# Final combine phase rebuilt as a four-slot result pipeline with delayed adds, plus an earlier first square root

A Trainium2 kernel in raw Bass, reviewed for correctness before it was run.

## The reference

~~~python
import numpy as np
import jax
import jax.numpy as jnp
def _softmax(x, axis=-1):
    return jax.nn.softmax(x, axis=axis)
def _gelu(x):
    return jax.nn.gelu(x, approximate=True)
def _silu(x):
    return jax.nn.silu(x)
def _sigmoid(x):
    return jax.nn.sigmoid(x)
def _layernorm(x, axis=-1, eps=1e-05):
    m = jnp.mean(x, axis=axis, keepdims=True)
    v = jnp.var(x, axis=axis, keepdims=True)
    return (x - m) / jnp.sqrt(v + eps)
def _scatter_add(tgt, idx, src, axis=0):
    return tgt.at[idx].add(src)
def _segment_sum(src, seg, n):
    return jax.ops.segment_sum(src, seg, n)
kernel_name = 'mk_adj_ffn_d1_adj_r2_ae7d67'
def setup_inputs(seed: int=0):
    np.random.seed(seed)
    _w = jnp.asarray
    def _rec_inputs():
        import jax
        import jax.numpy as jnp
        _gk = jax.random.key(seed)
        x = -0.0002928 + 1 * jax.random.normal(jax.random.fold_in(_gk, 1), (16, 512, 128), jnp.float32)
        _a = jax.random.bernoulli(jax.random.fold_in(_gk, 2), 0.00390625, (16, 512, 512))
        _a = jnp.logical_or(_a, jnp.swapaxes(_a, -1, -2))
        _a = jnp.logical_or(_a, jnp.eye(512, dtype=bool))
        adj = _a.astype(jnp.int32)
        return (x, adj)
    x, adj = _rec_inputs()
    def _L0_gnn_setup():
        import jax, jax.numpy as jnp
        import numpy as np
        key = jax.random.key(seed)
        k1, k2, k3, k4 = jax.random.split(key, 4)
        B, N, F, U = (8, 1024, 128, 128)
        x = jax.random.normal(k1, (B, N, F), dtype=jnp.float32)
        adj = jax.random.randint(k2, (B, N, N), 0, 2, dtype=jnp.int32)
        W_msg = jax.random.normal(k3, (F, U), dtype=jnp.float32) / np.sqrt(F)
        W_upd = jax.random.normal(k4, (F, U), dtype=jnp.float32) / np.sqrt(F)
        bias = jnp.zeros((U,), dtype=jnp.float32)
        return {'x': x, 'adj': adj, 'W_msg': W_msg, 'W_upd': W_upd, 'bias': bias}
    _L0_gnn_all = _L0_gnn_setup()
    _L0_gnn_in = {k: v for k, v in _L0_gnn_all.items() if k in ('W_msg', 'W_upd', 'bias')}
    del _L0_gnn_all
    def _L0_ffn_setup():
        import jax, jax.numpy as jnp
        import numpy as np
        TOP_K = 2
        LN_EPS = 1e-05
        key = jax.random.key(seed)
        ks = jax.random.split(key, 8)
        B, S, D, E, H = (16, 512, 128, 8, 512)
        x = jax.random.normal(ks[0], (B, S, D), dtype=jnp.float32)
        Wr = jax.random.normal(ks[1], (D, E), dtype=jnp.float32) * 0.1
        br = jnp.zeros((E,), dtype=jnp.float32)
        ln_g = jnp.ones((E, D), dtype=jnp.float32)
        ln_b = jnp.zeros((E, D), dtype=jnp.float32)
        W1 = jax.random.normal(ks[2], (E, D, H), dtype=jnp.float32) * (1.0 / np.sqrt(D))
        b1 = jnp.zeros((E, H), dtype=jnp.float32)
        W2 = jax.random.normal(ks[3], (E, H, D), dtype=jnp.float32) * (1.0 / np.sqrt(H))
        b2 = jnp.zeros((E, D), dtype=jnp.float32)
        return {'x': x, 'Wr': Wr, 'br': br, 'ln_g': ln_g, 'ln_b': ln_b, 'W1': W1, 'b1': b1, 'W2': W2, 'b2': b2}
    _L0_ffn_all = _L0_ffn_setup()
    _L0_ffn_in = {k: v for k, v in _L0_ffn_all.items() if k in ('Wr', 'br', 'ln_g', 'ln_b', 'W1', 'b1', 'W2', 'b2')}
    del _L0_ffn_all
    return {'x': x, 'adj': adj, 'L0_gnn_W_msg': _L0_gnn_in['W_msg'], 'L0_gnn_W_upd': _L0_gnn_in['W_upd'], 'L0_gnn_bias': _L0_gnn_in['bias'], 'L0_ffn_Wr': _L0_ffn_in['Wr'], 'L0_ffn_br': _L0_ffn_in['br'], 'L0_ffn_ln_g': _L0_ffn_in['ln_g'], 'L0_ffn_ln_b': _L0_ffn_in['ln_b'], 'L0_ffn_W1': _L0_ffn_in['W1'], 'L0_ffn_b1': _L0_ffn_in['b1'], 'L0_ffn_W2': _L0_ffn_in['W2'], 'L0_ffn_b2': _L0_ffn_in['b2']}
def reference(x, adj, L0_gnn_W_msg, L0_gnn_W_upd, L0_gnn_bias, L0_ffn_Wr, L0_ffn_br, L0_ffn_ln_g, L0_ffn_ln_b, L0_ffn_W1, L0_ffn_b1, L0_ffn_W2, L0_ffn_b2):
    import jax
    import jax.numpy as jnp
    def _L0_gnn_ref(x, adj, W_msg, W_upd, bias):
        import jax, jax.numpy as jnp
        import numpy as np
        a = adj.astype(x.dtype)
        h = jnp.einsum('bnf,fu->bnu', x, W_msg)
        msg_sum = jnp.einsum('bij,biu->bju', a, h)
        deg = jnp.sum(a, axis=1)
        messages = jnp.where(deg[..., None] > 0, msg_sum / jnp.maximum(deg, 1.0)[..., None], 0.0)
        out = jnp.einsum('bnf,fu->bnu', x, W_upd) + messages + bias
        return jax.nn.relu(out)
    def _L0_ffn_ref(x, Wr, br, ln_g, ln_b, W1, b1, W2, b2):
        import jax, jax.numpy as jnp
        import numpy as np
        TOP_K = 2
        LN_EPS = 1e-05
        B, S, D = x.shape
        N = B * S
        xt = x.reshape(N, D)
        logits = xt @ Wr + br
        probs = jax.nn.softmax(logits, axis=-1)
        top_p, top_idx = jax.lax.top_k(probs, TOP_K)
        weights = top_p / top_p.sum(axis=-1, keepdims=True)
        mu = xt.mean(axis=-1, keepdims=True)
        var = ((xt - mu) ** 2).mean(axis=-1, keepdims=True)
        xn = (xt - mu) * jax.lax.rsqrt(var + LN_EPS)
        xe = xn[None, :, :] * ln_g[:, None, :] + ln_b[:, None, :]
        h = jax.nn.gelu(jnp.einsum('end,edh->enh', xe, W1) + b1[:, None, :], approximate=False)
        y = jnp.einsum('enh,ehd->end', h, W2) + b2[:, None, :]
        y_tok = jnp.transpose(y, (1, 0, 2))
        sel = jnp.take_along_axis(y_tok, top_idx[:, :, None], axis=1)
        out = (weights[:, :, None] * sel).sum(axis=1)
        return out.reshape(B, S, D)
    x = x + _L0_gnn_ref(_layernorm(x, axis=-1), adj, L0_gnn_W_msg, L0_gnn_W_upd, L0_gnn_bias)
    x = x + _L0_ffn_ref(_layernorm(x, axis=-1), L0_ffn_Wr, L0_ffn_br, L0_ffn_ln_g, L0_ffn_ln_b, L0_ffn_W1, L0_ffn_b1, L0_ffn_W2, L0_ffn_b2)
    return x
_drawn_inputs = setup_inputs
def setup_inputs(seed=0):
    import zlib
    import numpy as np
    out = dict(_drawn_inputs(seed))
    spreads = {'L0_gnn_bias': (0.0, 0.1),
     'L0_ffn_br': (0.0, 0.1),
     'L0_ffn_ln_g': (1.0, 0.2),
     'L0_ffn_ln_b': (0.0, 0.1),
     'L0_ffn_b1': (0.0, 0.1),
     'L0_ffn_b2': (0.0, 0.1)}
    factors = {}
    for name, (base, spread) in spreads.items():
        noise = np.random.default_rng([zlib.crc32(name.encode()), seed]).standard_normal(out[name].shape)
        drawn = base * np.exp(spread * noise) if base else spread * noise
        out[name] = jnp.asarray(drawn.astype(out[name].dtype))
    for name, factor in factors.items():
        out[name] = (out[name] * factor).astype(out[name].dtype)
    return out
~~~

## The kernel before

This version passed the check below.

Parts that the change does not touch are left out, as marked.

~~~python
import concourse.bass as bass
from concourse import mybir
from contextlib import ExitStack
def graph_then_experts_kernel(nc, x, adj, W_msg, W_upd, bias, Wr, br, ln_g, ln_b, W1, b1, W2, b2, out):
    fp32, fp16, i32, u32 = mybir.dt.float32, mybir.dt.float16, mybir.dt.int32, mybir.dt.uint32
    ALU = mybir.AluOpType
    ACT = mybir.ActivationFunctionType
    AX = mybir.AxisListType.X
    P = 128
    B, N, D = x.shape
    E, _, HID = W1.shape
    K = 2
    T = N // P
    C = HID // P
    NODES = B * N
    H = B // 2
    Q = 2 * T
    ROWS = 512
    SUB = ROWS // P
    REGION = NODES + ROWS
    TILES = K * NODES // ROWS + E - 1
    SPARE = E * REGION
    RW = D + 1
    NOWHERE = 1 << 20
    EPS = 1e-5
    WSCALE = 64.0
    FAR = 3e38
    rows = nc.dram_tensor("expert_rows", [SPARE + ROWS, RW], fp32, kind="Internal").ap()
    results = nc.dram_tensor("expert_results", [K * NODES, D], fp32, kind="Internal").ap()
    ctx = ExitStack()
    with ctx:
        def sb(name, shape, dt=fp32):
            return ctx.enter_context(nc.sbuf_tensor(name, shape, dt))
        def pb(name, shape, dt=fp32):
            return ctx.enter_context(nc.psum_tensor(name, shape, dt))
        def sem(name):
            return ctx.enter_context(nc.semaphore(name))
# ... lines 38 to 124 left out
        t_expert = sb("t_expert", [1, TILES])
        t_row = sb("t_row", [1, TILES])
        tile_expert = sb("tile_expert", [1, TILES], i32)
        tile_row = sb("tile_row", [1, TILES], i32)
        W1_raw = [adj_int[i][:, :, :].bitcast(fp32) for i in range(2)]
        W2_raw = [adj16[i // 2][i % 2][:, :, :].rearrange("p t n -> p (t n)").bitcast(fp32).rearrange("p (a d) -> p a d", d=D)
                  for i in range(4)]
        tin = [sb(f"tin{q}", [P, SUB, RW]) for q in range(2)]
        result_row = sb("result_row", [P, TILES, SUB], u32)
        tin16 = [tin[q][:, :, :].bitcast(fp16) for q in range(2)]
        tT = [sb(f"tT{q}", [D, 2, ROWS], fp16) for q in range(2)]
        gel = [adj_int[q][:, :, :].bitcast(fp32) for q in range(2)]
        gelh, gell = [adj16[q][0] for q in range(2)], [adj16[q][1] for q in range(2)]
        y = [sb(f"y{q}", [P, SUB, D]) for q in range(2)]
        send_to = [sb(f"send_to{q}", [P, SUB], u32) for q in range(2)]
        weight = sb("weight", [P, K, B * T])
        ex = sb("ex", [P, B * T])
        ex1 = sb("ex1", [P, B * T])
        yk = [gel[q][:, 0:K, :].rearrange("p k (t d) -> p k t d", t=T) for q in range(2)]
        second = [gel[q][:, K, :].rearrange("p (t d) -> p t d", t=T) for q in range(2)]
        first = sb("first", [P, T, D])
        total = [gel[q][:, K + 1, :].rearrange("p (t d) -> p t d", t=T) for q in range(2)]
        bank = [pb(f"bank{i}", [P, 512]) for i in range(8)]
        ps_sum, ps_msg = bank[0:2], bank[2:4]
        ps_upd, ps_xnT, ps_rowT, ps_small = bank[4:8]
        ps_logit = ps_small[:, 0:Q * E]
        ps_rank = ps_small[:, Q * E:2 * Q * E]
        ps_placed = ps_small[:, 2 * Q * E:2 * Q * E + E]
        ps_deg = ps_small[:, 256:256 + Q]
        ps_hb = ps_small[:, 288:288 + E * C]
        ps_h = [bank[c][:, :] for c in range(C)]
        ps_tT = [bank[4 + q][:, :].bitcast(fp16) for q in range(2)]
        ps_y = bank[6:8]
        names = """x_in0 x_in1 adj_in0 adj_in1 const_in gains_in w1_in w2_in
            const_id0 const_id const_id16 wr_high wr_low bias_high bias_low const_tri0 const_tri const_pool const_dve
            bnA levelA gap_sqA dvarA sdA rsA shiftA xn xnT_ps xnT msg_ps upd_ps msg_high msg_low upd adj16
            sum_ps degm degr degw summed x2 bnB levelB gap_sqB dvarB sdB rsB half_out dvar2 sd2 rs2 rsBoth row32 row_high row_low
            rowT_ps rowT row_copied0 row_copied1 logit_ps lg0 lg lg2 member rank_ps pos picked dest free_row
            top1 hit1 key1 chosen1 onehot1 top2 hit2 key2 chosen2 onehot2 scattered0 scattered1
            gbT_ps gain offset b1T hb_ps h_bias w1h w1l w2h w2l
            cnt over ntile prod tile_end jump past texp t_expert moved t_row0 t_row1 table free_int
            pads held
            tin0 tin1 tT_ps tT result_row h_ps gel gelh gell y_ps y sent0 sent1
            ex ex1 wt0 weight yk0 yk1 second first total stored0 stored1""".split()
        s = {n: sem(n) for n in names}
        const_loads = [(Wm_sb[:, :], W_msg), (Wu_sb[:, :], W_upd),
                       (bias_row[:, :], bias.rearrange("(a n) -> a n", a=1)), (Wr_sb[:, :], Wr),
                       (br_all[:, :], br.rearrange("(a n) -> a n", a=1).broadcast_to([P, E]))]
        gain_loads = [(gb_rows[0:E, :], ln_g), (gb_rows[E:2 * E, :], ln_b),
                      (b1_rows[:, :], b1.rearrange("e (c p) -> (e c) p", p=P)),
                      (b2_all[:, :, :], b2.rearrange("(a e) d -> a e d", a=1).broadcast_to([P, E, D]))]
        block = ctx.enter_context(nc.Block())
        def pair_steps(eng, step):
            for n in range(4):
                step(n, n % 2)
            with eng.Fori(4, H - 1, 2) as n:
                step(n, 0)
                step(n + 1, 1)
            for n in (H, H + 1, H + 2):
                step(n, n % 2)
        def tile_steps(eng, step):
            for n in range(4):
                step(n, n % 2)
            with eng.Fori(4, TILES - 2, 2) as n:
                step(n, 0)
                step(n + 1, 1)
            for n in (TILES - 1, TILES, TILES + 1):
                step(n, n % 2)
        def has(n, lag, count=H):
            return not isinstance(n, int) or 0 <= n - lag < count
        def later(n, least):
            return not isinstance(n, int) or n >= least
        def loaded(eng, name, n, q, each=16):
            eng.wait_ge(s[f"{name}{q}"], each * (n // 2 + 1) if isinstance(n, int) else (n - q) * (each // 2) + each)
        def scattered(p, q):
            return 16 * K * Q * (p // 2) if isinstance(p, int) else 8 * K * Q * (p - q)
        def at(n):
            return slice(n, n + 1) if isinstance(n, int) else bass.ds(n, 1)
        def pair_of(p):
            return slice(2 * p, 2 * p + 2) if isinstance(p, int) else bass.ds(2 * p, 2)
        def pair_x2(p, g=None):
            part = slice(0, Q) if g is None else slice(g * T, (g + 1) * T)
            return x2[:, at(p), part, :].rearrange("p o t d -> p (o t) d")
        def block_x2(p, t):
            return x2[:, at(p), t, :].rearrange("p o d -> p (o d)")
        def graph(tensor, b):
            return tensor[at(b)]
        @block.sync
        def _(sp):
            def step(n, q):
                if has(n, 0):
                    if later(n, 2):
                        sp.wait_ge(s["dvarA"], n - 1)
                    sp.dma_start(x2[:, at(n), :, :].rearrange("p o t d -> p (o t) d"),
                                 x[pair_of(n)].rearrange("g (t p) d -> p (g t) d", p=P)).then_inc(s[f"x_in{q}"], 16)
                    for g in range(2):
                        if later(n, 1):
                            sp.wait_ge(s["adj16"], 2 * n + g - 1)
                        sp.dma_start(adj_int[g][:, :, :], adj[at(2 * n + g)].rearrange("o (t p) n -> p (o t) n", p=P))\
                            .then_inc(s[f"adj_in{g}"], 16)
                if has(n, 3):
                    sp.wait_ge(s["row_low"], 2 * (n - 3) + 2)
                    sp.dma_start(row[1 - q][:, 1, :, 0:D], row[1 - q][:, 0, :, 0:D]).then_inc(s[f"row_copied{1 - q}"], 16)
            pair_steps(sp, step)
            sp.dma_start(*gain_loads[3]).then_inc(s["gains_in"], 16)
            sp.wait_ge(s["adj16"], B)
            for i in range(2):
                sp.dma_start(W1_raw[i], W1.rearrange("e d h -> d e h")[:, 4 * i:4 * i + 4, :]).then_inc(s["w1_in"], 16)
# ... lines 233 to 243 left out
            for q in range(2):
                sp.wait_ge(s[f"scattered{q}"], 16 * K * Q * (H // 2))
            sp.wait_ge(s["table"], 1)
            def load_tile(t, q):
                start = sp.value_load(tile_row[0:1, at(t)], min_val=0, max_val=SPARE)
                if later(t, 2):
                    sp.wait_ge(s["tT_ps"], t - 1)
                    sp.wait_ge(s["result_row"], t - 1)
                sp.dma_start(tin[q][:, :, :], rows[bass.ds(start, ROWS), :].rearrange("(s p) w -> p s w", p=P)).then_inc(s[f"tin{q}"], 16)
            load_tile(0, 0)
            load_tile(1, 1)
            with sp.Fori(2, TILES - 2, 2) as t:
                load_tile(t, 0)
                load_tile(t + 1, 1)
            load_tile(TILES - 1, 0)
            for q in range(2):
                sp.wait_ge(s[f"sent{q}"], 16 * SUB * ((TILES + 1 - q) // 2))
            by_graph = results.rearrange("(k b t p) d -> b k p t d", k=K, b=B, p=P)
            def load_results(b, q):
                if later(b, 2):
                    sp.wait_ge(s["first"], b - 1)
                    sp.wait_ge(s["second"], b - 1)
                for k in range(K):
                    sp.dma_start(yk[q][:, k, :, :], graph(by_graph, b)[:, k].rearrange("o p t d -> p (o t) d")).then_inc(s[f"yk{q}"], 16)
            load_results(0, 0)
            load_results(1, 1)
            with sp.Fori(2, B - 1, 2) as b:
                load_results(b, 0)
                load_results(b + 1, 1)
        @block.gpsimd
        def _(pool):
            pool.memset(ident[:, :], 0.0).then_inc(s["const_id0"], 1)
            pool.wait_ge(s["const_id0"], 1)
            pool.affine_select(out=ident[:, :], in_=ident[:, :], compare_op=ALU.not_equal, fill=1.0,
                               base=0, pattern=[[-1, P]], channel_multiplier=1).then_inc(s["const_id"], 1)
            pool.wait_ge(s["const_id"], 1)
            pool.tensor_copy(ident16[:, :], ident[:, :]).then_inc(s["const_id16"], 1)
            pool.memset(earlier[:, :], 0.0).then_inc(s["const_tri0"], 1)
            pool.wait_ge(s["const_tri0"], 1)
            pool.affine_select(out=earlier[:, :], in_=earlier[:, :], compare_op=ALU.is_ge, fill=1.0,
                               base=0, pattern=[[-1, P]], channel_multiplier=1).then_inc(s["const_tri"], 1)
            pool.memset(ones16[:, :], 1.0)
            pool.memset(upto[:, :, :], 0.0).then_inc(s["const_tri0"], 1)
            pool.wait_ge(s["const_tri0"], 2)
            pool.affine_select(out=upto[:, :, :], in_=upto[:, :, :], compare_op=ALU.is_gt, fill=1.0,
                               base=0, pattern=[[-1, E], [1, E]], channel_multiplier=0)
            pool.iota(expert_no[:, :, :], pattern=[[0, Q], [1, E]], base=0, channel_multiplier=0,
# ... lines 291 to 303 left out
            def hold(before):
                if later(before, 1):
                    pool.wait_ge(s["held"], before)
                pool.tensor_tensor(held[:, :], ones16[:, 0:1], ones16[:, 0:1], ALU.mult).then_inc(s["held"], 1)
            def scatter(n, q):
                if not has(n, 3):
                    return
                p, q = n - 3, 1 - q
                pool.wait_ge(s["dest"], p + 1)
                loaded(pool, "row_copied", p, q)
                hold(p)
                for k in range(K):
# ... lines 316 to 331 left out
        def _(pe):
# ... lines 333 to 395 left out
            def neighbours(p, g, q):
                pe.wait_ge(s["msg_low"], 2 * p + g + 1)
                pe.wait_ge(s["adj16"], 2 * p + g + 1)
                if later(p, 1):
                    pe.wait_ge(s["summed"], p)
# ... lines 401 to 406 left out
            def degrees(p, q):
# ... lines 408 to 412 left out
                last.then_inc(s["sum_ps"], 1)
            def step(n, q):
                for g in range(2):
                    if has(n, 3):
# ... lines 417 to 465 left out
            def hidden(t, q, e):
                pe.wait_ge(s["tT"], t + 1)
                for c in range(C):
                    if c % 2 == 0 and later(t, 1):
                        pe.wait_ge(s["gel"], 2 * t + c // 2 - 1)
                    w = bass.ds(e * HID + c * P, P)
                    high, low = tT[q][:, 0, :], tT[q][:, 1, :]
# ... lines 473 to 500 left out
        def _(act):
# ... lines 502 to 504 left out
            act.mul(gain[:, :], ps_rowT[:, 0:E], WSCALE).then_inc(s["gain"], 1)
            act.activation(offset[:, :], ps_rowT[:, E:2 * E], ACT.Copy).then_inc(s["offset"], 1)
            act.activation(b1T[:, :], ps_rowT[:, 2 * E:2 * E + E * C], ACT.Copy).then_inc(s["b1T"], 1)
            act.wait_ge(s["const_pool"], 1)
            act.wait_ge(s["gain"], 1)
# ... lines 510 to 523 left out
            def turned_nodes(p, g):
                act.wait_ge(s["xnT_ps"], 2 * p + g + 1)
                if g == 0 and later(p, 1):
                    act.wait_ge(s["upd_ps"], 2 * p)
                act.activation(xnT[:, g * N:(g + 1) * N], ps_xnT[:, :], ACT.Copy).then_inc(s["xnT"], 1)
            def convert(p, g, q):
                act.wait_ge(s[f"adj_in{g}"], 16 * (p + 1))
                if later(p, 2):
                    act.wait_ge(s["sum_ps"], p - 1)
                act.activation(adj16[q][g][:, :, :], adj_int[g][:, :, :], ACT.Copy).then_inc(s["adj16"], 1)
            def root(p, w):
                act.wait_ge(s[f"dvar{w}"], p + 1)
                if later(p, 1):
                    act.wait_ge(s[f"rs{w}"], p)
                act.activation(sd[w][:, :], dvar[w][:, :], ACT.Sqrt, scale=1.0 / D, bias=eps_col[:, :]).then_inc(s[f"sd{w}"], 1)
            def root2(p, q):
                act.wait_ge(s["dvar2"], p + 1)
                act.activation(sd2[q][:, :], dvar2[:, :], ACT.Sqrt, scale=1.0 / D, bias=eps_col[:, :]).then_inc(s["sd2"], 1)
            def high_messages(p, g, q):
                part = slice(g * T, (g + 1) * T)
                act.wait_ge(s["msg_ps"], 2 * p + g + 1)
                act.activation(msgh[q][:, part, :], ps_msg[g][:, :].rearrange("p (t d) -> p t d", t=T), ACT.Copy)\
                   .then_inc(s["msg_high"], 1)
            def updates(p, g, q):
                part = slice(g * T, (g + 1) * T)
                act.wait_ge(s["upd_ps"], 2 * p + g + 1)
                if g == 0 and later(p, 2):
                    act.wait_ge(s["summed"], p - 1)
                act.activation(upd[q][:, part, :], ps_upd[:, :].rearrange("p (t d) -> p t d", t=T), ACT.Copy).then_inc(s["upd"], 1)
            def high_rows(p, q):
                for g in range(2):
                    part = slice(g * T, (g + 1) * T)
                    act.wait_ge(s["row32"], 2 * p + g + 1)
                    if g == 0 and later(p, 2):
                        act.wait_ge(s[f"scattered{q}"], scattered(p, q))
                    act.activation(row16[q][:, part, 0:D], row32[:, part, :], ACT.Copy).then_inc(s["row_high"], 1)
            def step(n, q):
                if has(n, 1):
                    nodes(n - 1, 0)
                if has(n, 3):
                    turned_rows(n - 3, 0)
                if has(n, 1):
                    nodes(n - 1, 1)
                    turned_nodes(n - 1, 0)
                if has(n, 3):
                    turned_rows(n - 3, 1)
                if has(n, 1):
                    turned_nodes(n - 1, 1)
                if has(n, 0):
                    convert(n, 0, q)
                if has(n, 1):
                    high_messages(n - 1, 0, 1 - q)
                    high_messages(n - 1, 1, 1 - q)
                if has(n, 2):
                    root(n - 2, "B")
                if has(n, 1):
                    updates(n - 1, 0, 1 - q)
                if has(n, 2):
                    root2(n - 2, q)
                if has(n, 1):
                    updates(n - 1, 1, 1 - q)
                if has(n, 0):
                    convert(n, 1, q)
                    root(n, "A")
                if has(n, 2):
                    high_rows(n - 2, q)
            pair_steps(act, step)
            act.wait_ge(s["w1_in"], 32)
            for e in range(E):
                last = act.activation(W1h[:, e * HID:(e + 1) * HID], W1_raw[e // 4][:, e % 4, :], ACT.Copy, scale=gain[:, e:e + 1])
            last.then_inc(s["w1h"], 1)
            act.wait_ge(s["w2_in"], 64)
            for i in range(4):
                last = act.mul(W2h[:, i * 2 * HID:(i + 1) * 2 * HID], W2_raw[i][:, :, :].rearrange("p a d -> p (a d)"), WSCALE)
            last.then_inc(s["w2h"], 1)
            act.wait_ge(s["member"], H)
            act.activation(ex[:, :], margin[:, :, :].rearrange("p b t -> p (b t)"), ACT.Exp).then_inc(s["ex"], 1)
            act.wait_ge(s["h_bias"], 1)
            act.wait_ge(s["table"], 1)
            def turned(t, q):
                act.wait_ge(s["tT_ps"], t + 1)
                if later(t, 2):
                    act.wait_ge(s["h_ps"], C * (t - 1))
                act.activation(tT[q][:, :, :].rearrange("p a r -> p (a r)"), ps_tT[q], ACT.Copy).then_inc(s["tT"], 1)
            def gelu(t, q):
                e = act.value_load(tile_expert[0:1, at(t)], min_val=0, max_val=E - 1)
                for c in range(C):
                    act.wait_ge(s["h_ps"], C * t + c + 1)
                    if c % 2 == 0 and later(t, 2):
                        act.wait_ge(s["gell"], 2 * (t - 2) + c // 2 + 1)
                    last = act.activation(gel[q][:, c, :], ps_h[c], ACT.Gelu, bias=h_bias[:, bass.ds(e * C + c, 1)],
                                          scale=1.0 / WSCALE)
                    if c % 2:
                        last.then_inc(s["gel"], 1)
            def tile_step(n, q):
                if has(n, -1, TILES):
                    turned(n + 1, 1 - q)
                if has(n, 0, TILES):
                    gelu(n, q)
            turned(0, 0)
            tile_steps(act, tile_step)
            act.wait_ge(s["weight"], 1)
            def weighted_second(b, q):
                loaded(act, "yk", b, q, 16 * K)
                if later(b, 2):
                    act.wait_ge(s["total"], b - 1)
                for t in range(T):
                    last = act.activation(second[q][:, t, :], yk[q][:, 1, t, :], ACT.Copy, scale=weight[:, 1, at(b * T + t)])
                last.then_inc(s["second"], 1)
            def store(b, q):
                act.wait_ge(s["total"], b + 1)
                act.dma_start(graph(out, b).rearrange("o (t p) d -> p (o t) d", p=P), total[q][:, :, :]).then_inc(s[f"stored{q}"], 16)
            def pair(b):
                weighted_second(b + 1, 1)
                store(b, 0)
                weighted_second(b + 2, 0)
                store(b + 1, 1)
            weighted_second(0, 0)
            pair(0)
            with act.Fori(2, B - 3, 2) as b:
                pair(b)
            weighted_second(B - 1, 1)
            store(B - 2, 0)
            store(B - 1, 1)
            for q in range(2):
                act.wait_ge(s[f"stored{q}"], 16 * (B // 2))
        @block.vector
        def _(dve):
            dve.wait_ge(s["const_pool"], 1)
            dve.wait_ge(s["const_in"], 16 * (3 + len(const_loads)))
            dve.tensor_copy(Wrh[:, :], Wr_sb[:, :]).then_inc(s["wr_high"], 1)
            dve.tensor_copy(bias_h[:, :], bias_row[:, :]).then_inc(s["bias_high"], 1)
            dve.wait_ge(s["wr_high"], 1)
            dve.tensor_tensor(Wrl[:, :], Wr_sb[:, :], Wrh[:, :], ALU.subtract).then_inc(s["wr_low"], 1)
            dve.wait_ge(s["bias_high"], 1)
            dve.tensor_tensor(bias_l[:, :], bias_row[:, :], bias_h[:, :], ALU.subtract).then_inc(s["bias_low"], 1)
            def wide(a, n=E):
                return a.unsqueeze(2).to_broadcast([P, Q, n])
            def block_stats(p, w, q, blocks):
                dve.wait_ge(s["bias_low"], 1)
                if w == "B":
                    dve.wait_ge(s["x2"], 2 * p + 2)
                else:
                    loaded(dve, "x_in", p, q)
                for t in blocks:
                    last = dve.bn_stats(stats[w][:, t, :], block_x2(p, t))
                last.then_inc(s[f"bn{w}"], 1)
            def both_halves(p, w, waits):
                dve.wait_ge(s[f"bn{w}"], waits)
                dve.tensor_tensor(gap[w][:, :], stats[w][:, :, 1], stats[w][:, :, 4], ALU.subtract)
                dve.tensor_tensor(spread[w][:, :], stats[w][:, :, 2], stats[w][:, :, 5], ALU.add)
                dve.tensor_tensor(mean2[w][:, :], stats[w][:, :, 1], stats[w][:, :, 4], ALU.add).then_inc(s[f"level{w}"], 1)
            def gap_square(p, w):
                dve.wait_ge(s[f"level{w}"], p + 1)
                dve.scalar_tensor_tensor(gap_sq[w][:, :], gap[w][:, :], D / 4.0, gap[w][:, :], ALU.mult, ALU.mult)\
                   .then_inc(s[f"gap_sq{w}"], 1)
            def variance(p, w):
                dve.wait_ge(s[f"gap_sq{w}"], p + 1)
                dve.tensor_tensor(dvar[w][:, :], gap_sq[w][:, :], spread[w][:, :], ALU.add).then_inc(s[f"dvar{w}"], 1)
            def inverse(p, w):
                dve.wait_ge(s[f"sd{w}"], p + 1)
                dve.reciprocal(rs[w][:, :], sd[w][:, :]).then_inc(s[f"rs{w}"], 1)
            def shift(p):
                dve.wait_ge(s["rsA"], p + 1)
                dve.scalar_tensor_tensor(shiftA[:, :], mean2["A"][:, :], -0.5, rs["A"][:, :], ALU.mult, ALU.mult)\
                   .then_inc(s["shiftA"], 1)
            def low_rows(p, g, q):
# ... lines 691 to 703 left out
            def degree_weight(p):
                dve.wait_ge(s["degr"], p + 1)
                dve.scalar_tensor_tensor(degw[:, :], ps_deg[:, :], 0.0, degr[:, :], ALU.is_gt, ALU.mult).then_inc(s["degw"], 1)
            def add_messages(p, q):
                dve.wait_ge(s["degw"], p + 1)
# ... lines 709 to 748 left out
            def members(p):
                dve.tensor_tensor(margin[:, at(p), :].rearrange("p o t -> p (o t)"), top[:, 1, :], top[:, 0, :], ALU.subtract)
                dve.wait_ge(s["onehot2"], p + 1)
                dve.tensor_tensor(member[:, :, :], onehot[:, 0, :, :], onehot[:, 1, :, :], ALU.add).then_inc(s["member"], 1)
            def low_messages(p, g, q):
                part = slice(g * T, (g + 1) * T)
# ... lines 755 to 757 left out
            def inner_a(p):
                dve.wait_ge(s["rsB"], p + 1)
                dve.tensor_tensor(half_out[:, :], dvar["B"][:, :], rs["B"][:, :], ALU.mult).then_inc(s["half_out"], 1)
            def inner_b(p):
                dve.wait_ge(s["half_out"], p + 1)
                dve.tensor_tensor(dvar2[:, :], half_out[:, :], rs["B"][:, :], ALU.mult).then_inc(s["dvar2"], 1)
            def places(p):
                dve.wait_ge(s["rank_ps"], p + 1)
                dve.tensor_tensor(pos[:, :, :], ps_rank[:, :].rearrange("p (t e) -> p t e", t=Q),
                                  free_row[:, :].unsqueeze(1).to_broadcast([P, Q, E]), ALU.add).then_inc(s["pos"], 1)
            def pick(p):
                dve.wait_ge(s["pos"], p + 1)
                dve.tensor_tensor(free_row[:, :], free_row[:, :], ps_placed[:, :], ALU.add).then_inc(s["free_row"], 1)
                dve.tensor_tensor(picked[:, :, :, :], onehot[:, :, :, :],
                                  pos[:, :, :].unsqueeze(1).to_broadcast([P, K, Q, E]), ALU.mult).then_inc(s["picked"], 1)
            def destinations(p, q):
                dve.wait_ge(s["picked"], p + 1)
                with nc.allow_low_precision(reason="summed in float32: one whole number under 2 ** 24, and zeros"):
                    dve.tensor_reduce(dest[q][:, :, :], picked[:, :, :, :], AX, ALU.add).then_inc(s["dest"], 1)
            def rows_a(p, q):
                dve.wait_ge(s["sd2"], p + 1)
                dve.reciprocal(rs2[:, :], sd2[q][:, :]).then_inc(s["rs2"], 1)
                dve.tensor_scalar(meanB[:, :], mean2["B"][:, :], 0.5, None, ALU.mult)
            def rows_b(p):
                dve.wait_ge(s["rs2"], p + 1)
                dve.tensor_tensor(rsBoth[:, :], rs["B"][:, :], rs2[:, :], ALU.mult).then_inc(s["rsBoth"], 1)
            def rows_c(p):
                dve.wait_ge(s["rsBoth"], p + 1)
                for g in range(2):
# ... lines 787 to 789 left out
                    last.then_inc(s["row32"], 1)
            def step(n, q):
                ahead, first, second, third = has(n, 0), has(n, 1), has(n, 2), has(n, 3)
                if first:
# ... lines 794 to 889 left out
            dve.wait_ge(s["over"], 1)
            dve.tensor_reduce(ntile[:, :], over[:, :, :], AX, ALU.add).then_inc(s["ntile"], 1)
            dve.wait_ge(s["ntile"], 1)
            dve.tensor_tensor(prod[:, :, :], ntile[:, :].unsqueeze(1).to_broadcast([1, E, E]), upto[:, :, :], ALU.mult)\
               .then_inc(s["prod"], 1)
            dve.tensor_scalar(jump[:, :], ntile[:, :], -float(ROWS), float(REGION), ALU.mult, ALU.add).then_inc(s["jump"], 1)
            dve.wait_ge(s["prod"], 1)
            dve.tensor_reduce(tile_end[:, :], prod[:, :, :], AX, ALU.add).then_inc(s["tile_end"], 1)
            dve.wait_ge(s["tile_end"], 1)
            dve.tensor_tensor(past[:, :, :], tile_no[:, :, :], tile_end[:, :].unsqueeze(1).to_broadcast([1, TILES, E]), ALU.is_ge)\
               .then_inc(s["past"], 1)
            dve.wait_ge(s["past"], 1)
            dve.wait_ge(s["jump"], 1)
            dve.tensor_reduce(t_expert[:, :], past[:, :, :], AX, ALU.add).then_inc(s["t_expert"], 1)
            dve.tensor_tensor(moved[:, :, :], past[:, :, :], jump[:, :].unsqueeze(1).to_broadcast([1, TILES, E]), ALU.mult)\
               .then_inc(s["moved"], 1)
            dve.wait_ge(s["moved"], 1)
            dve.tensor_reduce(t_row[:, :], moved[:, :, :], AX, ALU.add).then_inc(s["t_row0"], 1)
            dve.wait_ge(s["t_row0"], 1)
            dve.scalar_tensor_tensor(t_row[:, :], tile_no[:, :, 0], float(ROWS), t_row[:, :], ALU.mult, ALU.add)\
# ... lines 910 to 914 left out
            for e in range(E):
                last = dve.scalar_tensor_tensor(W1l[:, e * HID:(e + 1) * HID], W1_raw[e // 4][:, e % 4, :], gain[:, e:e + 1],
                                                W1h[:, e * HID:(e + 1) * HID], ALU.mult, ALU.subtract)
            last.then_inc(s["w1l"], 1)
            dve.wait_ge(s["w2h"], 1)
            for i in range(4):
                part = slice(i * 2 * HID, (i + 1) * 2 * HID)
                last = dve.scalar_tensor_tensor(W2l[:, part], W2_raw[i][:, :, :].rearrange("p a d -> p (a d)"), WSCALE, W2h[:, part],
                                                ALU.mult, ALU.subtract)
            last.then_inc(s["w2l"], 1)
            dve.wait_ge(s["hb_ps"], 1)
            dve.wait_ge(s["b1T"], 1)
            dve.tensor_tensor(h_bias[:, :], ps_hb[:, :], b1T[:, :], ALU.add).then_inc(s["h_bias"], 1)
            dve.wait_ge(s["ex"], 1)
            dve.tensor_scalar(ex1[:, :], ex[:, :], 1.0, None, ALU.add).then_inc(s["ex1"], 1)
            dve.wait_ge(s["ex1"], 1)
            dve.reciprocal(weight[:, 0, :], ex1[:, :]).then_inc(s["wt0"], 1)
            dve.wait_ge(s["wt0"], 1)
            dve.tensor_tensor(weight[:, 1, :], weight[:, 0, :], ex[:, :], ALU.mult).then_inc(s["weight"], 1)
            def note(t, q):
                loaded(dve, "tin", t, q)
                dve.tensor_copy(result_row[:, at(t), :].rearrange("p o u -> p (o u)"),
                                tin[q][:, :, D:RW].bitcast(u32).rearrange("p u a -> p (u a)")).then_inc(s["result_row"], 1)
            def split(t, q):
                for half in range(2):
                    part = slice(half * (C // 2), (half + 1) * (C // 2))
                    dve.wait_ge(s["gel"], 2 * t + half + 1)
                    dve.tensor_copy(gelh[q][:, part, :], gel[q][:, part, :]).then_inc(s["gelh"], 1)
                    dve.wait_ge(s["gelh"], 2 * t + half + 1)
                    dve.tensor_tensor(gell[q][:, part, :], gel[q][:, part, :], gelh[q][:, part, :], ALU.subtract)\
                       .then_inc(s["gell"], 1)
            def finish(t, q):
                e = dve.value_load(tile_expert[0:1, at(t)], min_val=0, max_val=E - 1)
                dve.wait_ge(s["y_ps"], t + 1)
                if later(t, 2):
                    dve.wait_ge(s[f"sent{q}"], 16 * SUB * (t // 2) if isinstance(t, int) else 8 * SUB * (t - q))
                dve.tensor_copy(send_to[q][:, :], result_row[:, at(t), :].rearrange("p o u -> p (o u)"))
                dve.scalar_tensor_tensor(y[q][:, :, :], ps_y[q][:, 0:SUB * D].rearrange("p (u d) -> p u d", u=SUB), 1.0 / WSCALE,
                                         b2_all[:, bass.ds(e, 1), :].to_broadcast([P, SUB, D]), ALU.mult, ALU.add)\
                   .then_inc(s["y"], 1)
            def tile_step(n, q):
                if has(n, 2, TILES):
                    finish(n - 2, q)
                if has(n, -1, TILES):
                    note(n + 1, 1 - q)
                if has(n, 0, TILES):
                    split(n, q)
            dve.wait_ge(s["gains_in"], 16)
            note(0, 0)
            tile_steps(dve, tile_step)
            x2_blocks = x2[:, :, :, :].rearrange("p h t d -> p (h t) d")
            def combine(b, q):
                loaded(dve, "yk", b, q, 16 * K)
                dve.wait_ge(s["weight"], 1)
                if later(b, 1):
                    dve.wait_ge(s["total"], b)
                for t in range(T):
                    last = dve.scalar_tensor_tensor(first[:, t, :], yk[q][:, 0, t, :], weight[:, 0, at(b * T + t)], x2_blocks[:, at(b * T + t), :].rearrange("p o d -> p (o d)"),
                                                    ALU.mult, ALU.add)
                last.then_inc(s["first"], 1)
                dve.wait_ge(s["first"], b + 1)
                dve.wait_ge(s["second"], b + 1)
                if later(b, 2):
                    dve.wait_ge(s[f"stored{q}"], 16 * (b // 2) if isinstance(b, int) else 8 * (b - q))
                dve.tensor_tensor(total[q][:, :, :], first[:, :, :], second[q][:, :, :], ALU.add).then_inc(s["total"], 1)
            combine(0, 0)
            combine(1, 1)
            with dve.Fori(2, B - 1, 2) as b:
                combine(b, 0)
                combine(b + 1, 1)
_INS = ["x", "adj", "L0_gnn_W_msg", "L0_gnn_W_upd", "L0_gnn_bias", "L0_ffn_Wr", "L0_ffn_br", "L0_ffn_ln_g", "L0_ffn_ln_b",
        "L0_ffn_W1", "L0_ffn_b1", "L0_ffn_W2", "L0_ffn_b2"]
def kernel(**inputs):
    import numpy as _np
    import concourse.bacc as _bacc
    from concourse import mybir as _mybir
    from concourse.bass_utils import run_bass_kernel_spmd as _run
    nc = _bacc.Bacc("TRN2", target_bir_lowering=False, num_devices=1)
    arrays, args = {}, []
    for name in _INS:
        a = _np.ascontiguousarray(inputs[name])
        arrays[f"in_{name}_dram"] = a
        args.append(nc.dram_tensor(f"in_{name}_dram", a.shape, _mybir.dt.from_np(a.dtype), kind="ExternalInput").ap())
    args.append(nc.dram_tensor("out_dram", (16, 512, 128), _mybir.dt.float32, kind="ExternalOutput").ap())
    graph_then_experts_kernel(nc, *args)
    r = _run(nc, [arrays], core_ids=[0])
    return r.results[0]["out_dram"]
~~~

## The change

The last phase reads both expert results of each graph, weights them, adds the residual and stores the output. The change gives the result loads four slots in the idle `adj16` memory, so the sync queue can run up to four graphs ahead. It double-buffers `first`, `second` and `total` inside `gel`, and runs the final add one graph behind the weighted first term so that VectorE does not stall on ScalarE. It also issues the first graph pair's square root before the adjacency conversions, so the first normalisation can start sooner.

~~~diff
--- before.py
+++ after.py
@@ -139,12 +139,13 @@
         send_to = [sb(f"send_to{q}", [P, SUB], u32) for q in range(2)]
         weight = sb("weight", [P, K, B * T])
         ex = sb("ex", [P, B * T])
         ex1 = sb("ex1", [P, B * T])
-        yk = [gel[q][:, 0:K, :].rearrange("p k (t d) -> p k t d", t=T) for q in range(2)]
-        second = [gel[q][:, K, :].rearrange("p (t d) -> p t d", t=T) for q in range(2)]
-        first = sb("first", [P, T, D])
-        total = [gel[q][:, K + 1, :].rearrange("p (t d) -> p t d", t=T) for q in range(2)]
+        yk = [adj16[i // 2][i % 2][:, :, :].rearrange("p t n -> p (t n)").bitcast(fp32).rearrange("p (k t d) -> p k t d", k=K, t=T)
+              for i in range(4)]
+        second = [gel[q][:, 0, :].rearrange("p (t d) -> p t d", t=T) for q in range(2)]
+        first = [gel[q][:, 2, :].rearrange("p (t d) -> p t d", t=T) for q in range(2)]
+        total = [gel[q][:, 1, :].rearrange("p (t d) -> p t d", t=T) for q in range(2)]
         bank = [pb(f"bank{i}", [P, 512]) for i in range(8)]
         ps_sum, ps_msg = bank[0:2], bank[2:4]
         ps_upd, ps_xnT, ps_rowT, ps_small = bank[4:8]
         ps_logit = ps_small[:, 0:Q * E]
@@ -164,9 +165,9 @@
             gbT_ps gain offset b1T hb_ps h_bias w1h w1l w2h w2l
             cnt over ntile prod tile_end jump past texp t_expert moved t_row0 t_row1 table free_int
             pads held
             tin0 tin1 tT_ps tT result_row h_ps gel gelh gell y_ps y sent0 sent1
-            ex ex1 wt0 weight yk0 yk1 second first total stored0 stored1""".split()
+            ex ex1 wt0 weight yk0 yk1 yk2 yk3 second first total stored0 stored1""".split()
         s = {n: sem(n) for n in names}
         const_loads = [(Wm_sb[:, :], W_msg), (Wu_sb[:, :], W_upd),
                        (bias_row[:, :], bias.rearrange("(a n) -> a n", a=1)), (Wr_sb[:, :], Wr),
                        (br_all[:, :], br.rearrange("(a n) -> a n", a=1).broadcast_to([P, E]))]
@@ -189,16 +190,24 @@
                 step(n, 0)
                 step(n + 1, 1)
             for n in (TILES - 1, TILES, TILES + 1):
                 step(n, n % 2)
+        def graph_steps(eng, step):
+            for b in range(4):
+                step(b, b)
+            with eng.Fori(4, B - 3, 4) as b:
+                for i in range(4):
+                    step(b + i, i)
         def has(n, lag, count=H):
             return not isinstance(n, int) or 0 <= n - lag < count
         def later(n, least):
             return not isinstance(n, int) or n >= least
         def loaded(eng, name, n, q, each=16):
             eng.wait_ge(s[f"{name}{q}"], each * (n // 2 + 1) if isinstance(n, int) else (n - q) * (each // 2) + each)
         def scattered(p, q):
             return 16 * K * Q * (p // 2) if isinstance(p, int) else 8 * K * Q * (p - q)
+        def results_in(eng, b, i):
+            eng.wait_ge(s[f"yk{i}"], 16 * K * (b // 4 + 1) if isinstance(b, int) else (b - i) * (4 * K) + 16 * K)
         def at(n):
             return slice(n, n + 1) if isinstance(n, int) else bass.ds(n, 1)
         def pair_of(p):
             return slice(2 * p, 2 * p + 2) if isinstance(p, int) else bass.ds(2 * p, 2)
@@ -258,19 +267,14 @@
             load_tile(TILES - 1, 0)
             for q in range(2):
                 sp.wait_ge(s[f"sent{q}"], 16 * SUB * ((TILES + 1 - q) // 2))
             by_graph = results.rearrange("(k b t p) d -> b k p t d", k=K, b=B, p=P)
-            def load_results(b, q):
-                if later(b, 2):
-                    sp.wait_ge(s["first"], b - 1)
-                    sp.wait_ge(s["second"], b - 1)
+            def load_results(b, i):
+                if later(b, 4):
+                    sp.wait_ge(s["total"], b - 3)
                 for k in range(K):
-                    sp.dma_start(yk[q][:, k, :, :], graph(by_graph, b)[:, k].rearrange("o p t d -> p (o t) d")).then_inc(s[f"yk{q}"], 16)
-            load_results(0, 0)
-            load_results(1, 1)
-            with sp.Fori(2, B - 1, 2) as b:
-                load_results(b, 0)
-                load_results(b + 1, 1)
+                    sp.dma_start(yk[i][:, k, :, :], graph(by_graph, b)[:, k].rearrange("o p t d -> p (o t) d")).then_inc(s[f"yk{i}"], 16)
+            graph_steps(sp, load_results)
         @block.gpsimd
         def _(pool):
             pool.memset(ident[:, :], 0.0).then_inc(s["const_id0"], 1)
             pool.wait_ge(s["const_id0"], 1)
@@ -568,8 +572,10 @@
                 if has(n, 3):
                     turned_rows(n - 3, 1)
                 if has(n, 1):
                     turned_nodes(n - 1, 1)
+                if isinstance(n, int) and n == 0:
+                    root(n, "A")
                 if has(n, 0):
                     convert(n, 0, q)
                 if has(n, 1):
                     high_messages(n - 1, 0, 1 - q)
@@ -583,8 +589,9 @@
                 if has(n, 1):
                     updates(n - 1, 1, 1 - q)
                 if has(n, 0):
                     convert(n, 1, q)
+                if has(n, 0) and later(n, 1):
                     root(n, "A")
                 if has(n, 2):
                     high_rows(n - 2, q)
             pair_steps(act, step)
@@ -622,30 +629,22 @@
                     gelu(n, q)
             turned(0, 0)
             tile_steps(act, tile_step)
             act.wait_ge(s["weight"], 1)
-            def weighted_second(b, q):
-                loaded(act, "yk", b, q, 16 * K)
+            def store(b, q):
+                act.dma_start(graph(out, b).rearrange("o (t p) d -> p (o t) d", p=P), total[q][:, :, :]).then_inc(s[f"stored{q}"], 16)
+            def weighted_second(b, i):
                 if later(b, 2):
                     act.wait_ge(s["total"], b - 1)
+                    store(b - 2, i % 2)
+                results_in(act, b, i)
                 for t in range(T):
-                    last = act.activation(second[q][:, t, :], yk[q][:, 1, t, :], ACT.Copy, scale=weight[:, 1, at(b * T + t)])
+                    last = act.activation(second[i % 2][:, t, :], yk[i][:, 1, t, :], ACT.Copy, scale=weight[:, 1, at(b * T + t)])
                 last.then_inc(s["second"], 1)
-            def store(b, q):
+            graph_steps(act, weighted_second)
+            for b in (B - 2, B - 1):
                 act.wait_ge(s["total"], b + 1)
-                act.dma_start(graph(out, b).rearrange("o (t p) d -> p (o t) d", p=P), total[q][:, :, :]).then_inc(s[f"stored{q}"], 16)
-            def pair(b):
-                weighted_second(b + 1, 1)
-                store(b, 0)
-                weighted_second(b + 2, 0)
-                store(b + 1, 1)
-            weighted_second(0, 0)
-            pair(0)
-            with act.Fori(2, B - 3, 2) as b:
-                pair(b)
-            weighted_second(B - 1, 1)
-            store(B - 2, 0)
-            store(B - 1, 1)
+                store(b, b % 2)
             for q in range(2):
                 act.wait_ge(s[f"stored{q}"], 16 * (B // 2))
         @block.vector
         def _(dve):
@@ -962,27 +961,26 @@
             dve.wait_ge(s["gains_in"], 16)
             note(0, 0)
             tile_steps(dve, tile_step)
             x2_blocks = x2[:, :, :, :].rearrange("p h t d -> p (h t) d")
-            def combine(b, q):
-                loaded(dve, "yk", b, q, 16 * K)
-                dve.wait_ge(s["weight"], 1)
-                if later(b, 1):
-                    dve.wait_ge(s["total"], b)
-                for t in range(T):
-                    last = dve.scalar_tensor_tensor(first[:, t, :], yk[q][:, 0, t, :], weight[:, 0, at(b * T + t)], x2_blocks[:, at(b * T + t), :].rearrange("p o d -> p (o d)"),
-                                                    ALU.mult, ALU.add)
-                last.then_inc(s["first"], 1)
+            def add(b, q):
                 dve.wait_ge(s["first"], b + 1)
                 dve.wait_ge(s["second"], b + 1)
                 if later(b, 2):
                     dve.wait_ge(s[f"stored{q}"], 16 * (b // 2) if isinstance(b, int) else 8 * (b - q))
-                dve.tensor_tensor(total[q][:, :, :], first[:, :, :], second[q][:, :, :], ALU.add).then_inc(s["total"], 1)
-            combine(0, 0)
-            combine(1, 1)
-            with dve.Fori(2, B - 1, 2) as b:
-                combine(b, 0)
-                combine(b + 1, 1)
+                dve.tensor_tensor(total[q][:, :, :], first[q][:, :, :], second[q][:, :, :], ALU.add).then_inc(s["total"], 1)
+            def combine(b, i):
+                results_in(dve, b, i)
+                for t in range(T):
+                    last = dve.scalar_tensor_tensor(first[i % 2][:, t, :], yk[i][:, 0, t, :], weight[:, 0, at(b * T + t)],
+                                                    x2_blocks[:, at(b * T + t), :].rearrange("p o d -> p (o d)"),
+                                                    ALU.mult, ALU.add)
+                last.then_inc(s["first"], 1)
+                if later(b, 1):
+                    add(b - 1, 1 - i % 2)
+            dve.wait_ge(s["weight"], 1)
+            graph_steps(dve, combine)
+            add(B - 1, 1)
 _INS = ["x", "adj", "L0_gnn_W_msg", "L0_gnn_W_upd", "L0_gnn_bias", "L0_ffn_Wr", "L0_ffn_br", "L0_ffn_ln_g", "L0_ffn_ln_b",
         "L0_ffn_W1", "L0_ffn_b1", "L0_ffn_W2", "L0_ffn_b2"]
 def kernel(**inputs):
     import numpy as _np
~~~

## The check

The check is the build for the chip, then a run in the instruction-level simulator with its race detector on. The run must end, and the outputs must be finite and agree with the reference within bounds. The ways it can end:

A. it passes
B. a data race: two accesses to the same memory (SBUF, PSUM or DRAM) that nothing orders, a PSUM bank conflict among them
C. a semaphore race: a wait that different increments can meet, or an increment or clear that is not ordered with a wait and can change what the wait sees
D. deadlock or hang: instructions wait on each other for ever, whether the build finds the cycle, the simulator stops, or the run times out
E. NaN or inf turns up in an output or on the way
F. wrong values: finite, but they differ from the reference by more than the check allows
G. a read of memory that was never written or still holds another tile's data, or an access out of bounds
H. the build refuses the kernel: no space, an operand or instruction that the hardware rules do not allow, or a check of the builder such as low-precision accumulation
I. the chip stops the program with an error

## The review, before the run

Sizes: B=16, T=4, K=2, D=128, H=8, TILES=39.

**Aliasing of `yk` on `adj16`.** Each `adj16[a][b]` holds 2048 fp16, which is 1024 fp32 = K·T·D, so the view fits. `W2_raw` already uses the same bitcast chain. These slots are `gelh` and `gell`, last read by PE in the second expert matmul. SP waits `sent0` and `sent1` for all 20 and 19 tiles. That reaches back through `y` and `y_ps` to those matmuls and to VectorE's `split`. Safe.

**`first`, `second`, `total` in `gel`.** They are rows 2, 0 and 1, so they are disjoint. The first writers wait on `yk`, which follows `sent`, so every `gelu` write and `split` read is finished. Safe.

**Loop coverage.** `graph_steps` does 0..3 statically. `Fori(4, 13, 4)` then gives 4, 8, 12, hence graphs 4..15. Indices `b + i` and `b * T + t` stay within 15 and 63.

**`yk0..3`.** Each graph adds 32. The dynamic wait `(b - i) * (4 * K) + 16 * K` gives 64, 96, 128 for trips 4, 8, 12, matching the static formula. Reloading slot i waits `total >= b - 3`, which is add(b-4). That add waited on `first` and `second` of b-4, so both readers are done. No later increment can meet an earlier wait.

**`second`.** ScalarE waits `total >= b - 1` before overwriting, so add(b-2) has read it. Safe.

**`total` and `stored`.** `store(b - 2)` follows `total >= b - 1`. Add(b) waits `stored{q} >= 16*(b//2)`, and the dynamic form `8*(b-q)` agrees (b=3, q=1: 16). Stores 0..13 run inside the loop and 14 and 15 after it, eight per parity, matching the final wait of 128.

**Deadlock.** weighted_second(b) needs add(b-2). That add runs inside combine(b-1), which needs load b-1, and load b-1 needs add(b-5). Every dependency points backwards.

**Early root.** For n=0, `root(0, "A")` needs only `dvarA >= 1`, which should come from x and constants rather than `adj16`. The `later(n, 1)` guard keeps the call count at one per pair.

**Space and numerics.** The separate `first` tensor is gone and two semaphores are added, still under the limit. The arithmetic is unchanged.

**Least trusted place: reuse of `first[q]` on VectorE.** The queue order is:
- combine(b-1) writes `first[(b-1)%2]`;
- add(b-2) reads `first[b%2]`;
- combine(b) writes `first[b%2]`.

The last two are adjacent. The only wait between them is `results_in(dve, b, i)`. For b=2 that is the `yk2` load, which waited on no `total` at all. For b≥4 the load waited only on add(b-4). Nothing that combine(b) waits on follows add(b-2).

The old code closed this same hazard on the single buffer with `dve.wait_ge(s["total"], b)` before the multiply-adds. The change deletes that wait. Because the add is delayed by one graph, two buffers still leave the read directly before the overwrite. The missing line is `total >= b - 1`.

In-order issue may make this harmless for values, so wrong numbers are unlikely. The question is whether the detector accepts program order within one engine. The kernel suggests it does not. It waits on its own engine's semaphores throughout. `hold` even orders repeated writes of a scratch tile on one engine with `pool.wait_ge(s["held"], before)`. The Trainium skill's VectorE page also says the drain between two vector instructions does not replace a semaphore for a same-engine dependence, though its measurement covers read-after-write. A detector that exempts same-engine write-after-read would let this version pass.

Chances: A 36%, B 54%, C 2%, D 2%, E 1%, F 2%, G 1%, H 2%, I 0%.

Forecast: B

## The result

The version failed with a data race.

~~~text
RaceCondition: Single-core race (core 0)
WRITE(adj_int0) without proper synchronization with prior op READ(adj_int0) which is DVE instruction #948, but this WRITE is only synchronized with DVE instructions through #943.
Prior Instruction I-5877 : DVE TensorTensor wait:S[second]>=1 out=[dt.float32@adj_int0_set+512:[[2048, 128], [1, 512]]] in=[dt.float32@adj_int0_set+1024:[[2048, 128], [1, 512]], dt.float32@adj_int0_set:[[2048, 128], [1, 512]]] op=AluOpType.add  update:S[total]++1
Current Instruction I-5879 : DVE TensorScalarPtr wait:S[yk2]>=32 out=[dt.float32@adj_int0_set+1024:[[2048, 128], [1, 128]]] in=[dt.float32@adj16_10_set:[[1024, 128], [1, 128]], dt.float32@weight_set+8:[[128, 128], [1, 1]], dt.float32@x2_set+1024:[[8192, 128], [1, 128]]] op0=AluOpType.mult reverse0=False op1=AluOpType.add reverse1=False apply_transpose=False is_tensor_scalar_addr=False is_scalar_tensor_tensor=True is_tensor_tensor_scan=False negate_second_output=False 
~~~

## The repair

A later version passed the same check. Against the failing version:

~~~diff
--- before.py
+++ after.py
@@ -964,18 +964,20 @@
             x2_blocks = x2[:, :, :, :].rearrange("p h t d -> p (h t) d")
             def add(b, q):
                 dve.wait_ge(s["first"], b + 1)
                 dve.wait_ge(s["second"], b + 1)
                 if later(b, 2):
                     dve.wait_ge(s[f"stored{q}"], 16 * (b // 2) if isinstance(b, int) else 8 * (b - q))
                 dve.tensor_tensor(total[q][:, :, :], first[q][:, :, :], second[q][:, :, :], ALU.add).then_inc(s["total"], 1)
             def combine(b, i):
                 results_in(dve, b, i)
+                if later(b, 2):
+                    dve.wait_ge(s["total"], b - 1)
                 for t in range(T):
                     last = dve.scalar_tensor_tensor(first[i % 2][:, t, :], yk[i][:, 0, t, :], weight[:, 0, at(b * T + t)],
                                                     x2_blocks[:, at(b * T + t), :].rearrange("p o d -> p (o d)"),
                                                     ALU.mult, ALU.add)
                 last.then_inc(s["first"], 1)
                 if later(b, 1):
                     add(b - 1, 1 - i % 2)
             dve.wait_ge(s["weight"], 1)
             graph_steps(dve, combine)
~~~

## Why

The fault is in VectorE's `combine`. It overwrites `first[i % 2]` with no wait showing that the earlier add from that buffer has finished.

VectorE's queue in this last phase begins like this:
- combine(0) writes `first[0]`, four multiply-adds, and the last one increments `first`;
- combine(1) writes `first[1]`, then calls add(0), which reads `first[0]` and increments `total`;
- combine(2) writes `first[0]` again.

The tool's operands name this point. The prior instruction reads `adj_int0_set+1024` and `adj_int0_set`, and writes `+512`. In `gel[0]` those are row 2 (`first[0]`), row 0 (`second[0]`) and row 1 (`total[0]`), 512 floats per row. With `wait:S[second]>=1`, that is add(0).

The current instruction writes `+1024` and waits `S[yk2]>=32`. It reads `weight_set+8` and `x2_set+1024`. Since b·T + t = 8 with T = 4, it is b=2, t=0. The x2 offset agrees, because 8·128 = 1024. It is the first multiply-add of combine(2).

The only wait between the two is `results_in(dve, b, i)`, here `yk2 >= 32`. That load is for graph 2, and `if later(b, 4)` keeps it from waiting on `total` at all. The wait therefore says nothing about add(0).

The newest VectorE work known to be finished comes from add(0)'s own `dve.wait_ge(s["first"], b + 1)`, which proves combine(0)'s last multiply-add. If the tool's numbers count VectorE's arithmetic in queue order, add(0) is #948, the four of combine(1) are #944 to #947, and combine(0)'s last is #943. That is the number in the message.

Later graphs have the same gap. For b≥4 the load waits `total >= b - 3`, which covers add(b-4). The waits inside add(b-2) do not cover add(b-2) itself. The run stopped at the first case, so the later ones were not run.

The old kernel had one `first` buffer and guarded it with `dve.wait_ge(s["total"], b)` before the multiply-adds. The change doubled the buffer and delayed the add by one graph, and it dropped the wait. With the delay, add(b-2) still sits directly before the overwrite from combine(b), so the second buffer does not replace the wait.

The repair is two lines in `combine`: `if later(b, 2):` and `dve.wait_ge(s["total"], b - 1)`. `total` reaches b-1 only when add(b-2) completes, and that add is the last reader of the buffer about to be written. The increment sits on the reading instruction itself. The wait is thus a true read-before-write order and not a way around the detector. It cannot deadlock, because add(b-2) stands earlier in the same queue and needs no later VectorE work.

The repair touches nothing else. The four `yk` slots, the `adj16` alias, ScalarE's stores, the `graph_steps` bounds and the early `root(n, "A")` stay as the change wrote them, and the repaired version passed.

The evidence does not show whether the unordered write ever gave a wrong value. It also does not show how much of the delayed add's overlap the new wait costs.

## On a chip

Nothing shown settles this. The Trainium skill's TensorE page calls VectorE's queue strict FIFO, and its VectorE page says the next operation does not start until the previous one's pipeline is empty, which would make this write-after-read harmless; but the VectorE page also says that a next operation that is not held starts earlier, and the stale data it measured between two operations on one engine is read-after-write.

## The review in hindsight

The review found the fault and chose the right letter. The deciding step was writing out VectorE's queue as "add(b-2) reads `first[b%2]`; combine(b) writes `first[b%2]`" and then asking what stands between them: "The only wait between them is `results_in(dve, b, i)`."

It followed that wait back to its source. For b=2 the `yk2` load waits on no `total`, which is the semaphore and trip the tool printed. It compared this with the deleted `dve.wait_ge(s["total"], b)` and named the missing condition, `total >= b - 1`, which is the line the repair adds.

Its one open point was whether the detector accepts program order inside one engine. It pointed at `hold`, where the GPSIMD engine waits on its own `held` semaphore before each repeated write. It also noted that the skill's measurement covers read-after-write, which is not the case here. The run answered the question: the detector does not accept program order for a write after a read on VectorE.

Its other closures (the aliases, the `yk` counts, the stores, the early root) agree with the repaired version, which kept those lines and passed. There is no real flaw to name.

## What to carry to other kernels

When a change doubles a buffer and also delays its reader by one step, recount the distance from the last read to the next write; the delay can use up the extra buffer. For every wait that is deleted, name the wait or explicit drain that now covers the same reuse and follow it back to the reader. In this race detector, program order on VectorE did not order a write after an earlier read, so check that a wait or an explicit drain ahead of the write shows the read complete; here the reading instruction's increment was already there and the wait was missing.
